# Softmax-conditioned mixing, then a blocked FFN with top-2 routed LoRA

A Trainium2 kernel in raw Bass, and a series of changes to it. Each change is traced through the code, then its result is given.

The tensor engine mixes each x tile into `y_ps`, the vector engine adds the bias into `ya`, and the result is split into f32r high and low parts for block products accumulated in `pa`, `pb`, `pc` and `pd`. `over_pairs` runs two plain pairs first and then a seven-product scheme for the rest, with the first two and last two of these unrolled and the others in a `Fori` loop. `hot`, 512 columns filled as `2 * PAR` blocks of 128, fixes `PAR` at 2, and `parity`, `P` columns filled as `PAR` blocks of `C`, fixes `C` at 64; `mlp_ps[0][0:K, 0:B]`, which takes the transposed 128-row `att_n`, fixes `B` at 128, so `NT` is 64 and `NP` is 32. The vector engine routes each tile into `mid`, which is transposed, split and multiplied by `lora_b` in `up`, while the vector and GpSimd engines add partial products into `out_sb`. Counting semaphores alone order the engines, and several early buffers share bytes with later ones through `over`.

## The inputs

The reference program's inputs, by name, type and shape:

~~~text
x: float32 [128, 64, 1024]
cond_128: float32 [128, 128]
L0_cond_W0: float32 [128, 128]
L0_cond_b0: float32 [128]
L0_cond_W1: float32 [128, 128]
L0_cond_b1: float32 [128]
L0_cond_W2: float32 [128, 8]
L0_cond_b2: float32 [8]
L0_cond_weight: float32 [8, 64, 64, 1]
L0_cond_bias_k: float32 [8, 64]
L0_ffn_base_W: float32 [1024, 1024]
L0_ffn_router_W: float32 [8, 1024]
L0_ffn_lora_A: float32 [8, 1024, 16]
L0_ffn_lora_B: float32 [8, 16, 1024]
~~~

## The kernel

This version passes the check below. Parts that the changes do not touch are left out, as marked.

~~~python
import concourse.bass as bass
from concourse import mybir
from contextlib import ExitStack
def adaln_ffn_kernel(nc, x, params, mix_t, bias_k, base_t, side, lora_b, out):
    f32, f32r = mybir.dt.float32, mybir.dt.float32r
    ALU, ACT, AX = mybir.AluOpType, mybir.ActivationFunctionType, mybir.AxisListType
    B, C, D = x.shape
    P = 128
    PAR = P // C
    NT = B // PAR
    NP = NT // 2
    K = bias_k.shape[0]
    E, R, _ = lora_b.shape
    ER = E * R
    SD = ER + E
    BANK = 512
    HALF = 4
    WP = 2
    NC = D // P
    CP = C // 2
    SCALING = 32 / 16
    TOP = 2
    B11, B21, T3, T1, T2, T4, B22 = range(7)
    BLOCK = HALF * BANK
    SIDE0 = 7 * BLOCK
    WCOLS = SIDE0 + NC * SD
    LEAD = SD
    HEAD = BANK - LEAD
# ... lines 29 to 32 left out
    bias_dram = nc.dram_tensor("bias_rows", [2, B * CP], f32)
    ctx = ExitStack()
    with ctx:
        def sem(name):
            return ctx.enter_context(nc.semaphore(name))
# ... lines 38 to 42 left out
        def over(name, cols, at, dt=f32, parts=P):
            return nc.alloc_sbuf_tensor_at(name, [parts, cols], dt, offset=at)
# ... lines 45 to 102 left out
        PCOLS = params.shape[1]
# ... lines 104 to 110 left out
        pick_half = over("pick_half", 2 * PAR * C, ya_at + 2 * PAR * P * 4)
        hot = over("hot", BANK, ya_at + 3 * BANK * 4, f32r)
        parity = over("parity", P, ya_at + 2 * BANK * 4)
        parity2 = over("parity2", PAR, ya_at + (2 * BANK + P) * 4)
        own_tile = over("own_tile", NT, ya_at + (2 * BANK + 2 * P) * 4)
        att_spread = over("att_spread", NT * K, p1_at)
        att_t = over("att_t", B, mid_at, parts=K)
        bk_sb = over("bk_sb", C, mid_at + 512, parts=K)
        bias_rows = over("bias_rows_sb", C, mid_at + 768)
        bias_parts = over("bias_parts", 2 * PAR * C, ya_at, parts=K)
        att, att_n, att_nm, att_sum = (over(f"att{n}", c, mid_at + 1024 + n * 32) for n, c in enumerate(
            (K, K, 1, 1)))
        pa = ctx.enter_context(nc.psum_tensor("pa", [P, 2 * BANK], f32))
        pb = ctx.enter_context(nc.psum_tensor("pb", [P, 2 * BANK], f32))
        pc = ctx.enter_context(nc.psum_tensor("pc", [P, BANK], f32))
        pd = ctx.enter_context(nc.psum_tensor("pd", [P, BANK], f32))
        y_ps = [ctx.enter_context(nc.psum_tensor(f"y_ps{h}", [P, BANK], f32)) for h in range(2)]
        mlp_ps = y_ps
        att_bc = pc[:, 0:2 * K]
        bias_ps, bias_bc = pd[:, 0:C], pd[:, C:C + 2 * PAR * C]
        BASE = slice(LEAD, LEAD + BANK)
        SMID = slice(LEAD + BANK, LEAD + BANK + ER)
        SLOG = slice(LEAD + BANK + ER, LEAD + BANK + SD)
        SALL = slice(LEAD + BANK, LEAD + BANK + SD)
# ... lines 135 to 165 left out
        op_lo_set = [sem(f"op_lo_set{n}") for n in range(7)]
        s3_set, s2_set, s1_set, s4_set = sem("s3_set"), sem("s2_set"), sem("s1_set"), sem("s4_set")
        p1_kept, u2_ready = sem("p1_kept"), sem("u2_ready")
        u2_in22, u2_in12, u2_in21 = sem("u2_in22"), sem("u2_in12"), sem("u2_in21")
        route_step, exps_ready, side_b_kept = sem("route_step"), sem("exps_ready"), sem("side_b_kept")
        mid_tr, mid_hi_ready, mid_lo_ready = sem("mid_tr"), sem("mid_hi_ready"), sem("mid_lo_ready")
        up11_mm, up12_mm, up21_mm, up22_mm = (sem(f"up{n}_mm") for n in (11, 12, 21, 22))
        out11_p12, out11_up, out12_done = sem("out11_p12"), sem("out11_up"), sem("out12_done")
        out21_p74, out21_up = sem("out21_p74"), sem("out21_up")
        out22_p7, out22_p5, out22_up = sem("out22_p7"), sem("out22_p5"), sem("out22_up")
        ROUTE = 12
        def first(p):
            return isinstance(p, int) and p == 0
        def last(p):
            return isinstance(p, int) and p == NP - 1
        def plain(p):
            return isinstance(p, int) and p < 2
        def opening(p):
            return isinstance(p, int) and p == 2
        def mixes_after(p):
            return not (isinstance(p, int) and p >= NP - 2)
        def over_pairs(eng, first_pair, second_pair, body):
            first_pair()
            second_pair()
            body(2, 0)
            body(3, 1)
            with eng.Fori(2, NP // 2 - 1) as i:
                for k in range(2):
                    body(i * 2 + k, k)
            for p in range(NP - 2, NP):
                body(p, p % 2)
        def w_piece(blk, n):
            at = blk * BLOCK + n * BLOCK // WP
            return slice(None), slice(at, at + BLOCK // WP)
        def half_block(n):
            return slice(None), slice(n * BLOCK // WP, (n + 1) * BLOCK // WP)
        def w_block(blk):
            return slice(None), slice(blk * BLOCK, (blk + 1) * BLOCK)
        def y_block(h, s):
            at = (2 * h + s) * BANK
            return ya[:, at:at + BANK]
        OPERAND = {A11: y_block(0, 0), A12: y_block(1, 0), S3: y_block(0, 1), A22: y_block(1, 1),
                   S2: s2[:, :], S1: s1[:, :], S4: y_block(1, 0)}
        W_SIDE = (slice(None), slice(SIDE0, WCOLS))
        block = ctx.enter_context(nc.Block())
        @block.sync
        def _(sp):
            sp.dma_start(mlp[:, :], params).then_inc(params_in, 16)
            sp.dma_start(mix_i[:, :], mix_t).then_inc(mix_i_in, 16)
            sp.dma_start(bk_sb[:, :], bias_k).then_inc(bk_in, 16)
            sp.dma_start(a_raw, base_t[0, :, :]).then_inc(a_in, 16)
            sp.dma_start(x_sb[0][:, :], x_t[0, :, :]).then_inc(x_in[0], 16)
            sp.dma_start(w_raw[W_SIDE], side).then_inc(side_in, 16)
            sp.dma_start(x_sb[1][:, :], x_t[1, :, :]).then_inc(x_in[1], 16)
            sp.dma_start(b_raw, base_t[2, :, :]).then_inc(b_in, 16)
            sp.dma_start(c_raw, base_t[1, :, :]).then_inc(c_in, 16)
            sp.dma_start(d_raw, base_t[3, :, :]).then_inc(d_in, 16)
            sp.dma_start(lb_raw[:, :], lora_b.rearrange("e r d -> (e r) d")).then_inc(lb_in, 16)
            sp.dma_start(w_raw[w_block(T1)], base_t[1, :, :]).then_inc(t1_in, 16)
            def next_x(n):
                for m in range(2):
                    sp.wait_ge(mixed, 4 * n + m - 1)
                    sp.dma_start(x_sb[m][:, :], x_t[2 * n + m, :, :]).then_inc(x_in[m], 16)
            def next_bias(n):
                for m in range(2):
                    sp.wait_ge(y_ready, 4 * n + m - 1)
                    sp.dma_start(bias_sb[m][:, :].rearrange("p (s r) -> p s r", s=2),
                                 bias_dram.rearrange("s (t r) -> t s r", t=NT)[2 * n + m, :, :].partition_broadcast(P)
                                 ).then_inc(bias_in[m], 16)
            def load_residual(p, k):
                for s in range(2):
                    if not (isinstance(p, int) and p < 2):
                        sp.wait_ge(out_stored[k][s], 8 * (p - k))
                    sp.dma_start(out_sb[k][s][:, :], x_rows[p, s, :, :]).then_inc(res_in[k][s], 16)
            next_x(1)
            sp.wait_ge(bias_out, 16)
            next_bias(1)
            load_residual(0, 0)
            next_x(2)
            next_bias(2)
            load_residual(1, 1)
            def body(p, k):
                store(p - 1, 1 - k)
                if not last(p):
                    load_residual(p + 1, 1 - k)
                if mixes_after(p):
                    next_x(p + 2)
                    next_bias(p + 2)
            def store(p, k):
                if plain(p):
                    sp.wait_ge(plain_out, 4 * p + 2)
                else:
                    sp.wait_ge(out11_up, p - 1)
                    sp.wait_ge(out12_done, p - 1)
                sp.dma_start(out_rows[p, 0, :, :], out_sb[k][0][:, :]).then_inc(out_stored[k][0], 16)
                if plain(p):
                    sp.wait_ge(plain_out, 4 * p + 4)
                else:
                    sp.wait_ge(out21_up, p - 1)
                    sp.wait_ge(out22_up, p - 1)
                sp.dma_start(out_rows[p, 1, :, :], out_sb[k][1][:, :]).then_inc(out_stored[k][1], 16)
            over_pairs(sp, lambda: None, lambda: body(1, 1), body)
            store(NP - 1, 1)
            for k in range(2):
                for s in range(2):
                    sp.wait_ge(out_stored[k][s], 16 * (NP // 2))
        @block.gpsimd
        def _(pool):
            nc.gpsimd.memset(ident[:, :], 0.0).then_inc(zeros_set, 1)
            nc.gpsimd.memset(earlier, 1.0).then_inc(zeros_set, 1)
            pool.wait_ge(zeros_set, 2)
            nc.gpsimd.affine_select(out=ident[:, :], in_=ident[:, :], compare_op=ALU.not_equal, fill=1.0,
                                    base=0, pattern=[[-1, P]], channel_multiplier=1).then_inc(consts_set, 1)
            nc.gpsimd.affine_select(out=earlier, in_=earlier, compare_op=ALU.is_gt, fill=0.0,
                                    base=0, pattern=[[1, E], [-1, E]], channel_multiplier=0).then_inc(consts_set, 1)
            for m in range(2):
                nc.gpsimd.memset(mix_w[m][:, :], 0.0).then_inc(zeros_set, 1)
            pool.wait_ge(a_in, 16)
            for n in range(WP):
                nc.gpsimd.tensor_copy(w_hi[w_piece(B11, n)], w_raw[w_piece(T2, n)]).then_inc(w_hi_set[B11], 1)
            for n in range(WP):
                pool.wait_ge(w_hi_set[B11], n + 1)
                nc.gpsimd.tensor_tensor(w_lo[w_piece(B11, n)], w_raw[w_piece(T2, n)],
                                        w_hi[w_piece(B11, n)].bitcast(f32), ALU.subtract).then_inc(w_lo_set[B11], 1)
            def add_to(blk, of, done):
                nc.gpsimd.dma_start(w_raw[w_block(blk)], neg[of][:, :], accum_op=ALU.add).then_inc(done, 16)
            def sum_s3(n):
                pool.wait_ge(y_ready, 4 * n + 2)
                nc.gpsimd.tensor_tensor(y_block(0, 1), y_block(0, 1), y_block(0, 0), ALU.subtract).then_inc(s3_set, 1)
            def sum_s2(n):
                pool.wait_ge(y_ready, 4 * n + 4)
                pool.wait_ge(s3_set, n - 1)
                if opening(n):
# ... lines 299 to 311 left out
            def add_u2(p, k):
                pool.wait_ge(u2_ready, p - 1)
                pool.wait_ge(out22_p7, p - 1)
                for s, half, done in ((1, 1, u2_in22), (0, 1, u2_in12), (1, 0, u2_in21)):
                    pool.wait_ge(res_in[k][s], 8 * (p - k) + 16)
                    o = out_sb[k][s][:, half * BANK:(half + 1) * BANK]
                    nc.gpsimd.tensor_tensor(o, o, u2[:, :], ALU.add).then_inc(done, 1)
            def first_pair():
                pool.wait_ge(t1_in, 16)
# ... lines 321 to 325 left out
            def second_pair():
                pool.wait_ge(w_lo_set[B11], WP)
                pool.wait_ge(neg_t3_set, WP)
                add_to(T2, 0, t2_made)
                pool.wait_ge(w_lo_set[B21], WP)
                pool.wait_ge(neg_t2_set, WP)
                add_to(T4, 1, t4_made)
# ... lines 333 to 335 left out
            def body(p, k):
                if not last(p):
                    sum_s3(p + 1)
                add_u2(p, k)
                if not last(p):
                    sum_s2(p + 1)
                    sums_s1_s4(p + 1)
            over_pairs(pool, first_pair, second_pair, body)
        @block.tensor
        def _(pe):
            def keep_warm(times):
                for _ in range(times):
                    nc.tensor.matmul(pb[:, 0:BANK], hot[:, 0:P], hot[:, :], start=True, stop=True)
            pe.wait_ge(hot_set, 1)
            pe.wait_ge(consts_set, 1)
            keep_warm(2)
            pe.wait_ge(params_in, 16)
            nc.tensor.matmul(mlp_ps[1][:, 0:P], w0_sb, cond_t, start=True, stop=True).then_inc(mlp_mm, 1)
            keep_warm(1)
            pe.wait_ge(mlp_act, 1)
            nc.tensor.matmul(mlp_ps[0][:, 0:P], w1_sb, h1[:, :], start=True, stop=True).then_inc(mlp_mm, 1)
            keep_warm(1)
            pe.wait_ge(mlp_act, 2)
            nc.tensor.matmul(mlp_ps[1][:, 0:K], h2[:, :], w2_sb, start=True, stop=True).then_inc(mlp_mm, 1)
            keep_warm(3)
            pe.wait_ge(att_step, 4)
            pe.wait_ge(pick_set, 1)
            for m in range(2):
                nc.tensor.matmul(att_bc[:, m * K:(m + 1) * K], pick_half[:, m * P:(m + 1) * P], att_n[:, :],
                                 start=True, stop=True).then_inc(att_bc_mm, 1)
            nc.tensor.transpose(mlp_ps[0][0:K, 0:B], att_n[:, :], ident[:, :]).then_inc(att_tr, 1)
            keep_warm(2)
            pe.wait_ge(bias_parts_set, 2 * PAR)
            nc.tensor.matmul(bias_bc, nc.const_aps.tensor(1.0, (K, P)), bias_parts[:, :], start=True, stop=True
                             ).then_inc(bias_bc_mm, 1)
            def mix_chunk(n, q, j):
                m, h = q % 2, q // 2
                if h == 0 and j == 0:
                    pe.wait_ge(x_in[m], 16 * n + 16)
                    pe.wait_ge(mix_set[m], PAR * n + PAR)
                if j == 0 and not (first(n) and h == 0):
                    pe.wait_ge(y_ready, 4 * n + q - 1)
                c = h * HALF + j
                mm = nc.tensor.matmul(y_ps[q % 2][:, j * P:(j + 1) * P], x_sb[m][:, c * P:(c + 1) * P],
                                      mix_w[m][:, :], start=True, stop=True)
                if j == HALF - 1:
                    mm.then_inc(mixed, 1)
            for q in range(2):
                for j in range(HALF):
# ... lines 385 to 388 left out
            SPLITS = ((op_hi, w_hi), (op_hi, w_lo), (op_lo, w_hi))
            def wait_operand(o, p):
                count = p - 1 if o in (S3, S2, S1, S4) else p + 1
                pe.wait_ge(op_hi_set[o], count)
                pe.wait_ge(op_lo_set[o], count)
# ... lines 394 to 396 left out
            def product(o, blk, to, j, begin):
                at = blk * BLOCK + j * BANK
                for n, (y, w) in enumerate(SPLITS):
                    mm = nc.tensor.matmul(to[:, 0:BANK], y[o][:, j * P:(j + 1) * P], w[:, at:at + BANK],
                                          start=(begin and j == 0 and n == 0), stop=(j == HALF - 1 and n == 2),
                                          skip_group_check=True)
                return mm
            def product_with_side(o, blk, to, j, half, begin):
                at = blk * BLOCK + j * BANK
                side = SIDE0 + (half * HALF + j) * SD
                for n, (y, w) in enumerate(SPLITS):
                    start, stop = (begin and j == 0 and n == 0), (j == HALF - 1 and n == 2)
                    nc.tensor.matmul(to[:, LEAD:BANK], y[o][:, j * P:(j + 1) * P], w[:, at:at + HEAD],
                                     start=start, stop=stop, skip_group_check=True)
                    tail = bass.AP(w[:, :].tensor, at + HEAD, [[WCOLS, P], [side - at - HEAD, 2], [1, SD]])
                    mm = nc.tensor.matmul(to[:, BANK:BANK + 2 * SD].rearrange("p (a n) -> p a n", a=2),
                                          y[o][:, j * P:(j + 1) * P], tail, start=start, stop=stop,
                                          skip_group_check=True)
                return mm
# ... lines 416 to 462 left out
            def transpose_mid(t, to=pd):
                pe.wait_ge(route_step, ROUTE * t + ROUTE)
                nc.tensor.transpose(to[:, 0:P], mid[:, :], ident[:, :]).then_inc(mid_tr, 1)
            def wait_mid(t):
                pe.wait_ge(mid_hi_ready, t + 1)
                pe.wait_ge(mid_lo_ready, t + 1)
            def up(half, to, begin, done):
                cols = slice(half * BANK, (half + 1) * BANK)
                for n, (m, w) in enumerate(((mid_hi, lb_hi), (mid_hi, lb_lo), (mid_lo, lb_hi))):
                    mm = nc.tensor.matmul(to[:, :], m[:, :], w[:, cols], start=(begin and n == 0), stop=(n == 2),
                                          skip_group_check=True)
                mm.then_inc(done, 1)
            def plain_up_base(half, to):
                for m, w in ((mid_hi, lb_hi), (mid_hi, lb_lo), (mid_lo, lb_hi)):
                    at = half * BANK
                    nc.tensor.matmul(to[:, LEAD:BANK], m[:, :], w[:, at:at + HEAD], start=False, stop=True,
                                     skip_group_check=True)
                    mm = nc.tensor.matmul(to[:, BANK:BANK + LEAD], m[:, :], w[:, at + HEAD:at + BANK], start=False,
                                          stop=True, skip_group_check=True)
                mm.then_inc(plain_up, 1)
            def plain_pair(p):
# ... lines 484 to 531 left out
                for j in range(HALF):
                    wait_low(w_lo_set[B22], j)
                    mm = plain_product(*a12, *b22, pc, j, False)
                    if j == HALF - 1:
# ... lines 536 to 546 left out
                mm.then_inc(a21_mm, 1)
                pe.wait_ge(plain_out, 4 * p + 2)
                transpose_mid(2 * p + 1, pc)
                for j in range(HALF):
                    mm = plain_product(*a22, *b22, pd, j, False)
                mm.then_inc(p4_mm, 1)
                wait_mid(2 * p + 1)
                plain_up_base(0, pb)
                up(1, pd, False, plain_up)
            def body(p, k):
                def mixed_in(q, j):
                    if not last(p):
                        mix_chunk(p + 1, q, j)
                wait_operand(A11, p)
                if opening(p):
                    pe.wait_ge(plain_out, 5)
                else:
                    pe.wait_ge(out11_p12, p - 2)
                pe.wait_ge(route_step, 2 * ROUTE * p - ROUTE)
                for j in range(HALF):
# ... lines 567 to 570 left out
                    if j == 1 and not opening(p):
                        pe.wait_ge(out11_up, p - 2)
                        transpose_mid(2 * p - 1)
                if not opening(p):
                    wait_mid(2 * p - 1)
                    up(0, pd, True, up21_mm)
                    pe.wait_ge(out12_done, p - 2)
                    up(1, pc, True, up22_mm)
                wait_operand(A12, p)
# ... lines 580 to 589 left out
                else:
                    pe.wait_ge(out21_p74, p - 2)
                    pe.wait_ge(side_b_kept, p - 2)
                for j in range(HALF):
# ... lines 594 to 600 left out
                    pe.wait_ge(plain_out, 8)
                else:
                    pe.wait_ge(out21_up, p - 2)
                for j in range(HALF):
                    wait_block(p, T2, j)
                    mm = product(S2, T2, pd, j, True)
                    if j == HALF - 1:
                        mm.then_inc(p6_mm, 1)
                    mixed_in(3, j)
                wait_operand(S1, p)
                if not opening(p):
                    pe.wait_ge(out22_up, p - 2)
                for j in range(HALF):
                    wait_block(p, T1, j)
                    mm = product(S1, T1, pc, j, True)
                    if j == HALF - 1:
                        mm.then_inc(p5_mm, 1)
                    if j == 2:
                        pe.wait_ge(u2_ready, p - 1)
                        transpose_mid(2 * p)
                wait_operand(A22, p)
                pe.wait_ge(out22_p7, p - 1)
                for j in range(HALF):
                    wait_block(p, T4, j)
                    mm = product_with_side(A22, T4, pb, j, 1, False)
                mm.then_inc(p4_mm, 1)
                wait_mid(2 * p)
                up(0, pd, True, up11_mm)
                wait_operand(S4, p)
                pe.wait_ge(out22_p5, p - 1)
                for j in range(HALF):
                    mm = product(S4, B22, pc, j, False)
                mm.then_inc(p3_mm, 1)
                up(1, pc, False, up12_mm)
            over_pairs(pe, lambda: plain_pair(0), lambda: plain_pair(1), body)
            pe.wait_ge(out11_up, NP - 2)
            transpose_mid(2 * NP - 1)
            wait_mid(2 * NP - 1)
            up(0, pd, True, up21_mm)
            pe.wait_ge(out12_done, NP - 2)
            up(1, pc, True, up22_mm)
        @block.scalar
        def _(act):
            nc.scalar.activation(warm[:, :], nc.const_aps.tensor(0.0, (P, 1)), ACT.Gelu)
            def take_hi(blk, n):
                nc.scalar.activation(w_hi[w_piece(blk, n)], w_raw[w_piece(T4 if blk == B21 else blk, n)],
                                     ACT.Copy).then_inc(w_hi_set[blk], 1)
            def negate(blk, to, done):
                for n in range(WP):
                    nc.scalar.activation(neg[to][half_block(n)], w_raw[w_piece(blk, n)], ACT.Copy,
                                         scale=-1.0).then_inc(done, 1)
            def place_mix(n, m):
                act.wait_ge(summed_set, 2 * n + m + 1)
                if first(n):
                    act.wait_ge(zeros_set, 4)
                else:
                    act.wait_ge(mixed, 4 * n + m - 1)
                for b in range(PAR):
                    rows = slice(b * C, (b + 1) * C)
                    dst = mix_w[m][rows, :].rearrange("i (s b c) -> i s b c", s=2, b=PAR)
                    nc.scalar.copy(dst[:, :, b, :], summed[m][rows, :].rearrange("i (s c) -> i s c", s=2)
                                   ).then_inc(mix_set[m], 1)
            act.wait_ge(params_in, 16)
            act.wait_ge(mlp_mm, 1)
            nc.scalar.activation(h1[:, :], mlp_ps[1][:, 0:P], ACT.Gelu, bias=b0_sb).then_inc(mlp_act, 1)
            act.wait_ge(mlp_mm, 2)
            nc.scalar.activation(h2[:, :], mlp_ps[0][:, 0:P], ACT.Gelu, bias=b1_sb).then_inc(mlp_act, 1)
            nc.scalar.activation(warm[:, :], nc.const_aps.tensor(0.0, (P, 1)), ACT.Exp)
            act.wait_ge(att_step, 2)
            nc.scalar.activation(exps[:, :], att[:, :], ACT.Exp, bias=att_nm[:, :],
                                 accum_out=att_sum[:, :]).then_inc(att_exp, 1)
            act.wait_ge(att_tr, 1)
            nc.scalar.copy(att_t[:, :], mlp_ps[0][0:K, 0:B]).then_inc(att_t_ready, 1)
            act.wait_ge(bk_in, 16)
            act.wait_ge(att_t_ready, 1)
            for b in range(2 * PAR):
                nc.scalar.activation(bias_parts[:, b * C:(b + 1) * C], bk_sb[:, :], ACT.Copy,
                                     scale=att_t[:, b:b + 1]).then_inc(bias_parts_set, 1)
            place_mix(0, 0)
            act.wait_ge(bias_bc_mm, 1)
            for m in range(2):
                nc.scalar.copy(bias_sb[m][:, :].rearrange("p (s b c) -> p b s c", s=2, b=PAR),
                               bias_bc[:, m * P:(m + 1) * P].rearrange("p (b s c) -> p b s c", s=2, b=PAR)
                               ).then_inc(bias_set, 1)
            place_mix(0, 1)
            act.wait_ge(side_in, 16)
            nc.scalar.activation(w_hi[W_SIDE], w_raw[W_SIDE], ACT.Copy).then_inc(side_hi_set, 1)
            def first_a11_high(m, done):
                act.wait_ge(y_ready, m + 1)
                cols = (slice(None), slice(None), m, slice(None))
                nc.scalar.activation(op_hi[A11][:, :].rearrange("p (j m r) -> p j m r", j=HALF, m=2)[cols],
                                     y_block(0, 0).rearrange("p (j m r) -> p j m r", j=HALF, m=2)[cols],
                                     ACT.Copy).then_inc(done, 1)
            def keep_biases():
                act.wait_ge(bias_mm, 1)
# ... lines 696 to 699 left out
            def split_high(o, p, set_by, count):
# ... lines 701 to 704 left out
                elif not first(p):
                    act.wait_ge(op_mm[o], p)
                nc.scalar.activation(op_hi[o][:, :], OPERAND[o], ACT.Copy).then_inc(op_hi_set[o], 1)
            def exponents(t):
                act.wait_ge(route_step, ROUTE * t + 2)
                nc.scalar.activation(exps[:, :], logits[:, :], ACT.Exp, bias=neg_max[:, :]).then_inc(exps_ready, 1)
            def split_mid(t, up_done, count, of=pd):
                act.wait_ge(mid_tr, t + 1)
                if up_done is not None:
                    act.wait_ge(up_done, count)
                nc.scalar.activation(mid_hi[:, :], of[:, 0:P], ACT.Copy).then_inc(mid_hi_ready, 1)
# ... lines 716 to 721 left out
            def split_a21(p):
                act.wait_ge(y_ready, 4 * p + 2)
                if not first(p):
                    act.wait_ge(a21_mm, p)
                nc.scalar.activation(a21_hi[:, :], y_block(0, 1), ACT.Copy).then_inc(a21_hi_set, 1)
# ... lines 727 to 785 left out
            def body(p, k):
                split_high(S2, p, s2_set, p - 1)
                if opening(p):
                    act.wait_ge(t4_made, 16)
                split_high(S1, p, s1_set, p - 1)
                if not opening(p):
                    split_mid(2 * p - 1, up12_mm, p - 2)
                keep_p1(p)
                split_high(A22, p, y_ready, 4 * p + 4)
                split_high(S4, p, s4_set, p - 1)
                if opening(p):
                    for n in range(WP):
                        take_hi(T4, n)
                exponents(2 * p)
                if not last(p):
                    split_high(A11, p + 1, y_ready, 4 * p + 6)
                    split_high(S3, p + 1, s3_set, p)
                if opening(p):
                    split_mid(2 * p, plain_up, 8)
                else:
                    split_mid(2 * p, up22_mm, p - 2)
                if not last(p):
                    split_high(A12, p + 1, y_ready, 4 * p + 8)
                if mixes_after(p):
                    for m in range(2):
                        place_mix(p + 2, m)
                exponents(2 * p + 1)
            over_pairs(act, first_pair, second_pair, body)
            split_mid(2 * NP - 1, up12_mm, NP - 2)
        @block.vector
        def _(dve):
            def take_lo(blk, n):
                dve.wait_ge(w_hi_set[blk], n + 1)
                nc.vector.tensor_tensor(w_lo[w_piece(blk, n)], w_raw[w_piece(T4 if blk == B21 else blk, n)],
                                        w_hi[w_piece(blk, n)].bitcast(f32), ALU.subtract).then_inc(w_lo_set[blk], 1)
            def scale_mix(n, m, to):
                dve.wait_ge(summed_set, 2 * n + m)
                nc.vector.tensor_tensor(to[:, :].rearrange("p (c k) -> p c k", k=K),
# ... lines 824 to 826 left out
            def sum_mix(n, m, of):
                dve.wait_ge(scaled_set, 2 * n + m + 1)
                if not first(n):
                    dve.wait_ge(mix_set[m], PAR * n)
                nc.vector.tensor_reduce(summed[m][:, :], of[:, :].rearrange("p (c k) -> p c k", k=K), AX.X,
                                        ALU.add).then_inc(summed_set, 1)
            dve.wait_ge(consts_set, 1)
            nc.vector.tensor_copy(hot[:, :].rearrange("j (b p) -> j b p", b=2 * PAR),
                                  ident[:, 0:2 * PAR].unsqueeze(2).broadcast_to([P, 2 * PAR, P])).then_inc(hot_set, 1)
            nc.vector.tensor_copy(pick_half[:, :].rearrange("j (b p) -> j b p", b=2 * PAR),
                                  ident[:, 0:2 * PAR].unsqueeze(2).broadcast_to([P, 2 * PAR, C])).then_inc(pick_set, 1)
            by_tile = ident[:, :].rearrange("j (t b) -> j t b", b=PAR)
            nc.vector.tensor_reduce(parity2[:, :], by_tile.rearrange("j t b -> j b t"), AX.X, ALU.add
                                    ).then_inc(pick_set, 1)
            nc.vector.tensor_reduce(own_tile[:, :], by_tile, AX.X, ALU.add).then_inc(pick_set, 1)
            dve.wait_ge(pick_set, 2)
            nc.vector.tensor_copy(parity[:, :].rearrange("j (b i) -> j b i", b=PAR),
                                  parity2[:, :].unsqueeze(2).broadcast_to([P, PAR, C])).then_inc(pick_set, 1)
            dve.wait_ge(mlp_mm, 3)
            dve.wait_ge(params_in, 16)
            nc.vector.tensor_tensor(att[:, :], mlp_ps[1][:, 0:K], b2_sb, ALU.add).then_inc(att_step, 1)
            dve.wait_ge(att_step, 1)
            nc.vector.tensor_reduce(att_nm[:, :], att[:, :], AX.X, ALU.max, negate=True).then_inc(att_step, 1)
# ... lines 850 to 855 left out
            for m in range(2):
# ... lines 857 to 862 left out
                sum_mix(0, m, scaled)
            dve.wait_ge(pick_set, 4)
            nc.vector.tensor_tensor(att_spread[:, :].rearrange("j (t k) -> j t k", k=K),
                                    own_tile[:, :].unsqueeze(2).broadcast_to([P, NT, K]),
                                    att_n[:, :].unsqueeze(1).broadcast_to([P, NT, K]), ALU.mult).then_inc(spread_set, 1)
            def low_side():
                dve.wait_ge(side_hi_set, 1)
                nc.vector.tensor_tensor(w_lo[W_SIDE], w_raw[W_SIDE], w_hi[W_SIDE].bitcast(f32),
                                        ALU.subtract).then_inc(side_lo_set, 1)
            dve.wait_ge(bias_set, 2)
            def add_bias(n, q):
                m, h = q % 2, q // 2
                dve.wait_ge(mixed, 4 * n + q + 1)
                if h == 0 and not first(n):
                    dve.wait_ge(bias_in[m], 16 * n)
                    dve.wait_ge(op_lo_set[A11], n)
                    if isinstance(n, int) and n < 3:
                        dve.wait_ge(a21_lo_set, n)
                    else:
                        dve.wait_ge(s1_set, n - 2)
                        dve.wait_ge(op_lo_set[S3], n - 2)
                if h == 1 and not first(n):
                    dve.wait_ge(op_lo_set[A22], n)
                    if isinstance(n, int) and n < 3:
                        dve.wait_ge(op_lo_set[A12], n)
                    else:
                        dve.wait_ge(op_lo_set[S4], n - 2)
                to = ya[:, 2 * h * BANK:2 * (h + 1) * BANK].rearrange("p (s j m r) -> p j s m r", s=2, j=HALF, m=2)
                nc.vector.tensor_tensor(to[:, :, :, m, :],
                                        y_ps[q % 2][:, :].rearrange("p (j s r) -> p j s r", j=HALF, s=2),
                                        bias_sb[m][:, :].rearrange("p (s r) -> p s r", s=2).unsqueeze(1).broadcast_to(
                                            [P, HALF, 2, C]),
                                        ALU.add).then_inc(y_ready, 1)
            def split_low(o, p):
                if o == A11 and first(p):
                    dve.wait_ge(a11_first_set, 1)
                dve.wait_ge(op_hi_set[o], p - 1 if o in (S3, S2, S1, S4) else p + 1)
                nc.vector.tensor_tensor(op_lo[o][:, :], OPERAND[o], op_hi[o][:, :].bitcast(f32),
                                        ALU.subtract).then_inc(op_lo_set[o], 1)
            def route_logits(t, log):
                nc.vector.tensor_copy(logits[:, :], log).then_inc(route_step, 1)
                dve.wait_ge(route_step, ROUTE * t + 1)
                nc.vector.tensor_reduce(neg_max[:, :], logits[:, :], AX.X, ALU.max, negate=True).then_inc(route_step, 1)
            def route_choice(t):
                other = logits[:, :].unsqueeze(1).broadcast_to([P, E, E])
# ... lines 908 to 934 left out
            def split_mid(t, of=pd):
                dve.wait_ge(mid_hi_ready, t + 1)
                nc.vector.tensor_tensor(mid_lo[:, :], of[:, 0:P], mid_hi[:, :].bitcast(f32),
                                        ALU.subtract).then_inc(mid_lo_ready, 1)
            def add_into(k, s, half, src, done):
                o = out_sb[k][s][:, half * BANK:(half + 1) * BANK]
                nc.vector.tensor_tensor(o, src, o, ALU.add).then_inc(done, 1)
            def finish_out12(p, k):
                dve.wait_ge(up12_mm, p - 1)
                dve.wait_ge(u2_in12, p - 1)
                add_into(k, 0, 1, pc[:, :], out12_done)
            def finish_odd(p, k):
                dve.wait_ge(up21_mm, p - 1)
                dve.wait_ge(out21_p74, p - 1)
                add_into(k, 1, 0, pd[:, :], out21_up)
                dve.wait_ge(up22_mm, p - 1)
                dve.wait_ge(out22_p5, p - 1)
                add_into(k, 1, 1, pc[:, :], out22_up)
            def add_side_b(p):
                dve.wait_ge(p4_mm, p + 1)
                nc.vector.tensor_tensor(side_b[:, :], pb[:, SALL], p1[:, BANK:], ALU.add).then_inc(side_b_kept, 1)
                dve.wait_ge(side_b_kept, p - 1)
                route_logits(2 * p + 1, side_b[:, ER:])
                route_choice(2 * p + 1)
                route_weigh(2 * p + 1, side_b[:, 0:ER])
# ... lines 960 to 963 left out
            def make_u2(p):
# ... lines 965 to 968 left out
                else:
                    dve.wait_ge(u2_in21, p - 2)
                nc.vector.tensor_tensor(u2[:, :], pd[:, :], p1[:, 0:BANK], ALU.add).then_inc(u2_ready, 1)
            def add_p12(p, k):
                dve.wait_ge(res_in[k][0], 8 * (p - k) + 16)
                add_into(k, 0, 0, pa[:, BASE], out11_p12)
            def add_p5(p, k):
                dve.wait_ge(p5_mm, p - 1)
                dve.wait_ge(u2_in22, p - 1)
                add_into(k, 1, 1, pc[:, :], out22_p5)
            def add_up11_p74(p, k):
                dve.wait_ge(up11_mm, p - 1)
                dve.wait_ge(out11_p12, p - 1)
                add_into(k, 0, 0, pd[:, :], out11_up)
                dve.wait_ge(u2_in21, p - 1)
                add_into(k, 1, 0, pb[:, BASE], out21_p74)
            def split_a21(p):
                dve.wait_ge(a21_hi_set, p + 1)
                nc.vector.tensor_tensor(a21_lo[:, :], y_block(0, 1), a21_hi[:, :].bitcast(f32),
                                        ALU.subtract).then_inc(a21_lo_set, 1)
            def mix_for(n):
                for m in range(2):
                    scale_mix(n, m, scaled)
                    sum_mix(n, m, scaled)
            def plain_add(p, s):
                dve.wait_ge(res_in[p][s], 16)
                dve.wait_ge(plain_up, 4 * p + 2 * s + 2)
                add_into(p, s, 0, (pb if s else pa)[:, BASE], plain_out)
                add_into(p, s, 1, (pd if s else pc)[:, :], plain_out)
            def first_pair():
                add_bias(0, 0)
                add_bias(0, 1)
                split_low(A11, 0)
                low_side()
                split_a21(0)
                for n in range(WP):
                    take_lo(B21, n)
                add_bias(0, 2)
                add_bias(0, 3)
                split_low(A12, 0)
                split_low(A22, 0)
                dve.wait_ge(att_rows_set, 1)
                mix_for(1)
                for n in range(WP):
                    dve.wait_ge(b12_hi_set, n + 1)
                    nc.vector.tensor_tensor(w_hi[w_piece(T2, n)], w_raw[w_piece(T3, n)],
                                            w_hi[w_piece(T4, n)].bitcast(f32), ALU.subtract).then_inc(b12_lo_set, 1)
                dve.wait_ge(c11_mm, 1)
                route_logits(0, pa[:, SLOG])
                route_choice(0)
                route_weigh(0, pa[:, SMID])
# ... lines 1020 to 1062 left out
                plain_add(1, 0)
                add_bias(2, 3)
                split_low(S3, 2)
                split_mid(3, pc)
                split_low(A12, 2)
                dve.wait_ge(neg_t2_set, WP)
                for n in range(WP):
                    take_lo(T2, n)
                plain_add(1, 1)
            def body(p, k):
                mixing = not last(p)
                mixes = mixes_after(p)
                if not opening(p):
                    finish_out12(p - 1, 1 - k)
                split_low(S2, p)
                if not opening(p):
                    split_mid(2 * p - 1)
                split_low(S1, p)
                if mixing:
                    add_bias(p + 1, 0)
                if not opening(p):
                    finish_odd(p - 1, 1 - k)
                split_low(A22, p)
                split_low(S4, p)
                if opening(p):
                    for n in range(WP):
                        take_lo(T4, n)
                if mixes:
                    dve.wait_ge(op_lo_set[S1], p - 1)
                    scale_mix(p + 2, 0, s1)
                    sum_mix(p + 2, 0, s1)
                dve.wait_ge(p2_mm, p + 1)
                route_logits(2 * p, pa[:, SLOG])
                if mixing:
                    add_bias(p + 1, 1)
                route_choice(2 * p)
                route_weigh(2 * p, pa[:, SMID])
                if mixing:
                    split_low(A11, p + 1)
                add_p7(p, k)
                if mixing:
                    add_bias(p + 1, 2)
                    split_low(S3, p + 1)
                if mixes:
                    scale_mix(p + 2, 1, s1)
                    sum_mix(p + 2, 1, s1)
                make_u2(p)
                if mixing:
                    add_bias(p + 1, 3)
                add_p12(p, k)
                split_mid(2 * p)
                if mixing:
                    split_low(A12, p + 1)
                add_p5(p, k)
                add_side_b(p)
                add_up11_p74(p, k)
            over_pairs(dve, first_pair, second_pair, body)
            finish_out12(NP - 1, 1)
            split_mid(2 * NP - 1)
            finish_odd(NP - 1, 1)
    return nc
def lay_out(np, x, cond_128, L0_cond_W0, L0_cond_b0, L0_cond_W1, L0_cond_b1, L0_cond_W2, L0_cond_b2, L0_cond_weight,
            L0_cond_bias_k, L0_ffn_base_W, L0_ffn_router_W, L0_ffn_lora_A, L0_ffn_lora_B):
    P = 128
    K, C = L0_cond_bias_k.shape
    D = L0_ffn_base_W.shape[0]
    params = np.concatenate([cond_128.T, L0_cond_W0, L0_cond_W1, L0_cond_W2, L0_cond_b0[:, None],
                             L0_cond_b1[:, None], np.broadcast_to(L0_cond_b2, (P, K))], axis=1)
    mix = L0_cond_weight.reshape(K, C // 2, 2, C)
    base_t = L0_ffn_base_W.T.reshape(2, D // 2 // P, P, 2, D // 2).transpose(0, 3, 2, 1, 4).reshape(4, P, -1)
    columns = np.concatenate([L0_ffn_lora_A.transpose(1, 0, 2).reshape(D, -1), L0_ffn_router_W.T], axis=1)
    return dict(x=x, params=params, mix_t=np.tile(mix.transpose(3, 2, 1, 0).reshape(C, -1), (P // C, 1)),
                bias_k=L0_cond_bias_k.reshape(K, C // 2, 2).transpose(0, 2, 1).reshape(K, C), base_t=base_t,
                side=columns.reshape(D // P, P, -1).transpose(1, 0, 2).reshape(P, -1), lora_b=L0_ffn_lora_B)
def kernel(**inputs):
# ... lines 1138 to 1142 left out
    for name, laid in lay_out(np, **{n: np.asarray(a) for n, a in inputs.items()}).items():
        a = np.ascontiguousarray(laid)
        arrays[f"in_{name}"] = a
        args.append(nc.dram_tensor(f"in_{name}", a.shape, mybir.dt.from_np(a.dtype), kind="ExternalInput").ap())
    shape = inputs['x'].shape
    args.append(nc.dram_tensor("out", shape, mybir.dt.float32, kind="ExternalOutput").ap())
# ... lines 1149 to 1152 left out
~~~

## The check

Each version is built for the chip and then run in the instruction-level simulator with its race detector on. The run must end, and the outputs must be finite and agree with the reference within bounds. A version can fail by a data race (a PSUM bank conflict among them), a semaphore race, a deadlock, NaN or inf, wrong values, a read of memory that it has not written, or a refusal by the build. The simulator fills memory that was never written with NaN and refuses most reads of bytes that still belong to an earlier tile.

## Change 1, to the kernel above

~~~diff
--- before.py
+++ after.py
@@ -117,7 +117,7 @@
         att_t = over("att_t", B, mid_at, parts=K)
         bk_sb = over("bk_sb", C, mid_at + 512, parts=K)
         bias_rows = over("bias_rows_sb", C, mid_at + 768)
-        bias_parts = over("bias_parts", 2 * PAR * C, ya_at, parts=K)
+        bias_parts = over("bias_parts", 2 * PAR * C, ya_at + (2 * BANK + 2 * P + NT) * 4, parts=K)
         att, att_n, att_nm, att_sum = (over(f"att{n}", c, mid_at + 1024 + n * 32) for n, c in enumerate(
             (K, K, 1, 1)))
         pa = ctx.enter_context(nc.psum_tensor("pa", [P, 2 * BANK], f32))
~~~

The change moves `bias_parts` from the start of the `ya` region to the columns directly behind `own_tile`. Two things are to be checked: whether the matmul into `bias_bc` has read `bias_parts` before `add_bias` writes `ya` there, and whether the `2 * PAR * C` columns of `bias_parts` share no bytes with `hot` while `keep_warm` reads it.

The four scalar activations fill `bias_parts`, and the matmul into `bias_bc` waits for `bias_parts_set` at `2 * PAR`. Its `bias_bc_mm` releases the two scalar copies that post `bias_set`, and the vector engine passes `dve.wait_ge(bias_set, 2)` before any `add_bias`. The matmul has read `bias_parts` by then, so the first place holds.

`own_tile` ends at column 1024 + 256 + 64 = 1344 of `ya`. `bias_parts` is 256 columns wide and now covers 1344 to 1599. `hot` starts at column `3 * BANK` = 1536. The block `b` = 3, columns 192 to 255 of `bias_parts`, therefore lies on the first 64 columns of `hot`, in partitions 0 to `K` - 1.

The tensor engine posts `att_tr` with its transpose and then issues `keep_warm(2)`, which reads `hot`. The scalar engine waits for `att_tr`, `bk_in` and its own `att_t_ready`; none covers those two matmuls, which post nothing. The write of block 3 is unordered with their reads. In the printed lines `hot` feeds only the warm-up product in `pb`, but the ordering rule is broken.

Verdict: it fails with a data race.

Result: the version failed with a data race.

~~~text
RaceCondition: Single-core race (core 0)
WRITE(bias_parts_123) without proper synchronization with prior op READ(hot_115) which is PE instruction #15, but this WRITE is only synchronized with PE instructions through #13.
Prior Instruction I-590 :  PE Matmult out=[dt.float32@pb_set:[[1024, 128], [1, 512]]] in=[dt.float32r@hot_115_set:[[512, 128], [1, 512]], dt.float32r@hot_115_set:[[512, 128], [1, 128]]] start_tensor_calc=True stop_tensor_calc=True tile_size=(128, 128) tile_position=(0, 0) 
Current Instruction I-2339 : ACT Activation out=[dt.float32@bias_parts_123_set+192:[[256, 8], [1, 64]]] in=[dt.float32@bk_sb_121_set:[[64, 8], [1, 64]], 0, dt.float32@att_t_120_set+3:[[128, 8], [1, 1]], 0] func=ActivationFunctionType.Copy  update:S[bias_parts_set]++1
~~~

## Change 2, to the kernel above

~~~diff
--- before.py
+++ after.py
@@ -348,16 +348,22 @@
                     nc.tensor.matmul(pb[:, 0:BANK], hot[:, 0:P], hot[:, :], start=True, stop=True)
             pe.wait_ge(hot_set, 1)
             pe.wait_ge(consts_set, 1)
+            copies = P // K
+            def copied(cols):
+                return cols.unsqueeze(1).broadcast_to([P, copies, K])
+            def copies_of(to):
+                return to.rearrange("p (a k) -> p a k", k=K)
             keep_warm(2)
             pe.wait_ge(params_in, 16)
             nc.tensor.matmul(mlp_ps[1][:, 0:P], w0_sb, cond_t, start=True, stop=True).then_inc(mlp_mm, 1)
-            keep_warm(1)
+            keep_warm(2)
             pe.wait_ge(mlp_act, 1)
             nc.tensor.matmul(mlp_ps[0][:, 0:P], w1_sb, h1[:, :], start=True, stop=True).then_inc(mlp_mm, 1)
-            keep_warm(1)
+            keep_warm(2)
             pe.wait_ge(mlp_act, 2)
-            nc.tensor.matmul(mlp_ps[1][:, 0:K], h2[:, :], w2_sb, start=True, stop=True).then_inc(mlp_mm, 1)
-            keep_warm(3)
+            nc.tensor.matmul(copies_of(mlp_ps[1][:, 0:P]), h2[:, :], copied(w2_sb), start=True, stop=True
+                             ).then_inc(mlp_mm, 1)
+            keep_warm(4)
             pe.wait_ge(att_step, 4)
             pe.wait_ge(pick_set, 1)
             for m in range(2):
~~~

The change issues more `keep_warm` matmuls and widens the third MLP matmul to `P` columns by repeating `w2_sb` through a broadcast access pattern. Two things are to be checked: whether the columns `0:K` of `mlp_ps[1]` still hold the product of `h2` and `w2_sb`, and whether the earlier contents of `mlp_ps[1][:, 0:P]` have been read before the wider write.

`copied(w2_sb)` repeats the `K` columns of `w2_sb` along a middle dimension, and `copies_of` views output column `a * K + k` as (a, k). Each output column is thus the product of `h2` with column k, and a = 0 is exactly `0:K`. The 32-byte spacing of `att` and `att_n` holds eight floats, and `sum_mix` reduces the 512 columns of `s1` in groups of `K` to the 64 columns of `summed`, so `K` is 8, `copies` is 16 and the 128 columns stay inside the 512 of `y_ps[1]`. The same instruction posts the third `mlp_mm`, so the vector engine's `dve.wait_ge(mlp_mm, 3)` covers its read.

The first MLP matmul's result in `mlp_ps[1][:, 0:P]` is read by the Gelu into `h1`, which posts `mlp_act` 1. The wide matmul stands behind `pe.wait_ge(mlp_act, 2)`, so that read is over.

The added `keep_warm` calls write only `pb` and post nothing. They read `hot`, columns 1536 to 2047 of `ya`, which `add_bias(0, 2)` overwrites after `mixed` reaches 3. Later matmuls post that count, and the Trainium skill's page "TensorE: Matmul & The Clock Gate" has matmuls complete in program order.

Verdict: it passes the check.

Result: the version passed the check.

## Change 3, to the kernel above

~~~diff
--- before.py
+++ after.py
@@ -172,6 +172,7 @@
         up11_mm, up12_mm, up21_mm, up22_mm = (sem(f"up{n}_mm") for n in (11, 12, 21, 22))
         out11_p12, out11_up, out12_done = sem("out11_p12"), sem("out11_up"), sem("out12_done")
         out21_p74, out21_up = sem("out21_p74"), sem("out21_up")
+        out12_p5 = sem("out12_p5")
         out22_p7, out22_p5, out22_up = sem("out22_p7"), sem("out22_p5"), sem("out22_up")
         ROUTE = 12
         def first(p):
@@ -553,6 +554,41 @@
                 wait_mid(2 * p + 1)
                 plain_up_base(0, pb)
                 up(1, pd, False, plain_up)
+            def closing(p):
+                wait_operand(A22, p)
+                pe.wait_ge(out22_p7, p - 1)
+                for j in range(HALF):
+                    mm = product_with_side(A22, T4, pb, j, 1, False)
+                    if j == HALF - 1:
+                        mm.then_inc(p4_mm, 1)
+                    if j == 2:
+                        pe.wait_ge(u2_ready, p - 1)
+                        transpose_mid(2 * p)
+                wait_mid(2 * p)
+                up(0, pd, True, up11_mm)
+                pe.wait_ge(y_ready, 4 * NP)
+                up(1, y_ps[1], True, up12_mm)
+                wait_operand(S1, p)
+                pe.wait_ge(out22_up, p - 2)
+                for j in range(HALF):
+                    mm = product(S1, T1, pc, j, True)
+                    if j == HALF - 1:
+                        mm.then_inc(p5_mm, 1)
+                    if j == 2:
+                        transpose_mid(2 * p + 1, y_ps[0])
+                wait_operand(S4, p)
+                for j in range(HALF):
+                    mm = product(S4, B22, y_ps[1], j, False)
+                    if j == HALF - 1:
+                        mm.then_inc(p3_mm, 1)
+                    if j == 1:
+                        wait_mid(2 * p + 1)
+                        pe.wait_ge(out11_up, p - 1)
+                        up(0, pd, True, up21_mm)
+                    if j == 2:
+                        pe.wait_ge(out22_p5, p - 1)
+                        pe.wait_ge(out12_p5, 1)
+                        up(1, pc, True, up22_mm)
             def body(p, k):
                 def mixed_in(q, j):
                     if not last(p):
@@ -607,6 +643,9 @@
                     if j == HALF - 1:
                         mm.then_inc(p6_mm, 1)
                     mixed_in(3, j)
+                if last(p):
+                    closing(p)
+                    return
                 wait_operand(S1, p)
                 if not opening(p):
                     pe.wait_ge(out22_up, p - 2)
@@ -633,12 +672,6 @@
                 mm.then_inc(p3_mm, 1)
                 up(1, pc, False, up12_mm)
             over_pairs(pe, lambda: plain_pair(0), lambda: plain_pair(1), body)
-            pe.wait_ge(out11_up, NP - 2)
-            transpose_mid(2 * NP - 1)
-            wait_mid(2 * NP - 1)
-            up(0, pd, True, up21_mm)
-            pe.wait_ge(out12_done, NP - 2)
-            up(1, pc, True, up22_mm)
         @block.scalar
         def _(act):
             nc.scalar.activation(warm[:, :], nc.const_aps.tensor(0.0, (P, 1)), ACT.Gelu)
@@ -811,7 +844,7 @@
                         place_mix(p + 2, m)
                 exponents(2 * p + 1)
             over_pairs(act, first_pair, second_pair, body)
-            split_mid(2 * NP - 1, up12_mm, NP - 2)
+            split_mid(2 * NP - 1, up12_mm, NP - 2, y_ps[0])
         @block.vector
         def _(dve):
             def take_lo(blk, n):
@@ -1069,6 +1102,22 @@
                 for n in range(WP):
                     take_lo(T2, n)
                 plain_add(1, 1)
+            def closing(p, k):
+                add_side_b(p)
+                add_up11_p74(p, k)
+                split_mid(2 * p + 1, y_ps[0])
+                add_p5(p, k)
+                dve.wait_ge(u2_in12, p - 1)
+                add_into(k, 0, 1, pc[:, :], out12_p5)
+                dve.wait_ge(up21_mm, p - 1)
+                dve.wait_ge(out21_p74, p - 1)
+                add_into(k, 1, 0, pd[:, :], out21_up)
+                dve.wait_ge(up22_mm, p - 1)
+                dve.wait_ge(out22_p5, p - 1)
+                add_into(k, 1, 1, pc[:, :], out22_up)
+                dve.wait_ge(p3_mm, p - 1)
+                dve.wait_ge(out12_p5, 1)
+                add_into(k, 0, 1, y_ps[1][:, :], out12_done)
             def body(p, k):
                 mixing = not last(p)
                 mixes = mixes_after(p)
@@ -1113,13 +1162,13 @@
                 split_mid(2 * p)
                 if mixing:
                     split_low(A12, p + 1)
-                add_p5(p, k)
-                add_side_b(p)
-                add_up11_p74(p, k)
+                if last(p):
+                    closing(p, k)
+                else:
+                    add_p5(p, k)
+                    add_side_b(p)
+                    add_up11_p74(p, k)
             over_pairs(dve, first_pair, second_pair, body)
-            finish_out12(NP - 1, 1)
-            split_mid(2 * NP - 1)
-            finish_odd(NP - 1, 1)
     return nc
 def lay_out(np, x, cond_128, L0_cond_W0, L0_cond_b0, L0_cond_W1, L0_cond_b1, L0_cond_W2, L0_cond_b2, L0_cond_weight,
             L0_cond_bias_k, L0_ffn_base_W, L0_ffn_router_W, L0_ffn_lora_A, L0_ffn_lora_B):
~~~

The change gives the last pair its own `closing` order on the tensor and vector engines, using `y_ps[0]` for the last transpose and `y_ps[1]` for the S4 product. Two things are to be checked: whether `pc` keeps the S1 product until both `out22_p5` and `out12_p5` are posted, and whether `mid_hi` and `mid_lo` are replaced only after `up(1, y_ps[1], True, up12_mm)` has read them.

For p = 31 the S1 product fills `pc` after `out22_up` 29. The tensor engine's last transpose goes to `y_ps[0]`, S4 to `y_ps[1]` and `up(0, pd, True, up21_mm)` to `pd`; the next write to `pc` stands behind `pe.wait_ge(out22_p5, p - 1)` and `pe.wait_ge(out12_p5, 1)`. The vector engine posts both from its two reads of `pc`, after `p5_mm` 30 and before it waits for `up22_mm`. Its preceding `split_mid` needs the transpose at `j == 2` of the S1 product, already issued by then. `pc` is kept and no circle forms.

`mid_hi` is replaced by the scalar engine's last `split_mid`, which waits for `up12_mm` at 30. Pairs 2 to 30 give 29, and `up(1, y_ps[1], True, up12_mm)` gives the thirtieth on its last matmul. Matmuls complete in program order, so both `up` calls have finished reading. `mid_lo` follows `mid_hi_ready` 64.

`y_ps` is free because `y_ready` 128 is four adds for each of 32 pairs. The S4 product accumulates with `begin` False onto that `up`, and `p3_mm` 30 gates the vector engine's read.

Verdict: it passes the check.

Result: the version passed the check.
